# A change to a kernel

A Trainium2 kernel in Tile for eight cores. Each change is traced through the code before it is run; then its result is given, and at the end why.

## The reference

~~~python
import numpy as np
import jax
import jax.numpy as jnp
def _softmax(x, axis=-1):
    return jax.nn.softmax(x, axis=axis)
def _gelu(x):
    return jax.nn.gelu(x, approximate=True)
def _silu(x):
    return jax.nn.silu(x)
def _sigmoid(x):
    return jax.nn.sigmoid(x)
def _layernorm(x, axis=-1, eps=1e-05):
    m = jnp.mean(x, axis=axis, keepdims=True)
    v = jnp.var(x, axis=axis, keepdims=True)
    return (x - m) / jnp.sqrt(v + eps)
def _scatter_add(tgt, idx, src, axis=0):
    return tgt.at[idx].add(src)
def _segment_sum(src, seg, n):
    return jax.ops.segment_sum(src, seg, n)
kernel_name = 'mk_seq_postln_d1_jaxref_r4_426656'
def setup_float32(seed: int=0):
    np.random.seed(seed)
    _w = jnp.asarray
    def _L0_attn_setup():
        import jax, jax.numpy as jnp
        import numpy as np
        from jax import lax
        H = 16
        MB = 16
        LR = 1.0
        ROPE_BASE = 10000.0
        LN_EPS = 1e-05
        def _rotate_half(u):
            u1, u2 = jnp.split(u, 2, axis=-1)
            return jnp.concatenate([-u2, u1], axis=-1)
        key = jax.random.key(0)
        ks = jax.random.split(key, 4)
        B, S, D = (4, 1024, 512)
        x = jax.random.normal(ks[0], (B, S, D), dtype=jnp.float32)
        scale = 1.0 / np.sqrt(D)
        Wk = jax.random.normal(ks[1], (D, D), dtype=jnp.float32) * scale
        Wv = jax.random.normal(ks[2], (D, D), dtype=jnp.float32) * scale
        Wo = jax.random.normal(ks[3], (D, D), dtype=jnp.float32) * scale
        ln_gamma = jnp.ones((D,), dtype=jnp.float32)
        ln_beta = jnp.zeros((D,), dtype=jnp.float32)
        return {'x': x, 'Wk': Wk, 'Wv': Wv, 'Wo': Wo, 'ln_gamma': ln_gamma, 'ln_beta': ln_beta}
    _L0_attn_in = _L0_attn_setup()
    def _L0_ffn_setup():
        import jax, jax.numpy as jnp
        import numpy as np
        H = 512
        E = 8
        TOPK = 2
        I_MOE = 256
        I_SH = 1024
        def _silu_and_mul(gu):
            g, u = jnp.split(gu, 2, axis=-1)
            return jax.nn.silu(g) * u
        key = jax.random.key(0)
        ks = jax.random.split(key, 6)
        s = lambda *sh: 1.0 / np.sqrt(sh[-2])
        hidden_states = jax.random.normal(ks[0], (2, 256, H), dtype=jnp.float32)
        w_gate = jax.random.normal(ks[1], (H, E), dtype=jnp.float32) * (1.0 / np.sqrt(H))
        w_gate_up = jax.random.normal(ks[2], (E, H, 2 * I_MOE), dtype=jnp.float32) * (1.0 / np.sqrt(H))
        w_down = jax.random.normal(ks[3], (E, I_MOE, H), dtype=jnp.float32) * (1.0 / np.sqrt(I_MOE))
        w_sh_gate_up = jax.random.normal(ks[4], (H, 2 * I_SH), dtype=jnp.float32) * (1.0 / np.sqrt(H))
        w_sh_down = jax.random.normal(ks[5], (I_SH, H), dtype=jnp.float32) * (1.0 / np.sqrt(I_SH))
        return {'hidden_states': hidden_states, 'w_gate': w_gate, 'w_gate_up': w_gate_up, 'w_down': w_down, 'w_sh_gate_up': w_sh_gate_up, 'w_sh_down': w_sh_down}
    _L0_ffn_in = _L0_ffn_setup()
    _d = {'L0_attn_x': _L0_attn_in['x'], 'L0_attn_Wk': _L0_attn_in['Wk'], 'L0_attn_Wv': _L0_attn_in['Wv'], 'L0_attn_Wo': _L0_attn_in['Wo'], 'L0_attn_ln_gamma': _L0_attn_in['ln_gamma'], 'L0_attn_ln_beta': _L0_attn_in['ln_beta'], 'L0_ffn_w_gate': _L0_ffn_in['w_gate'], 'L0_ffn_w_gate_up': _L0_ffn_in['w_gate_up'], 'L0_ffn_w_down': _L0_ffn_in['w_down'], 'L0_ffn_w_sh_gate_up': _L0_ffn_in['w_sh_gate_up'], 'L0_ffn_w_sh_down': _L0_ffn_in['w_sh_down']}
    _x0 = _d['L0_attn_x']
    _d['L0_attn_x'] = jax.random.normal(jax.random.fold_in(jax.random.key(0), 1), (4, 512, 512), dtype=_x0.dtype)
    del _x0
    return _d
def reference_float32(L0_attn_x, L0_attn_Wk, L0_attn_Wv, L0_attn_Wo, L0_attn_ln_gamma, L0_attn_ln_beta, L0_ffn_w_gate, L0_ffn_w_gate_up, L0_ffn_w_down, L0_ffn_w_sh_gate_up, L0_ffn_w_sh_down):
    def _L0_attn_ref(x, Wk, Wv, Wo, ln_gamma, ln_beta):
        import jax, jax.numpy as jnp
        import numpy as np
        from jax import lax
        H = 16
        MB = 16
        LR = 1.0
        ROPE_BASE = 10000.0
        LN_EPS = 1e-05
        def _rotate_half(u):
            u1, u2 = jnp.split(u, 2, axis=-1)
            return jnp.concatenate([-u2, u1], axis=-1)
        B, S, Dm = x.shape
        Dh = Dm // H
        k = (x @ Wk.T).reshape(B, S, H, Dh).transpose(0, 2, 1, 3)
        v = (x @ Wv.T).reshape(B, S, H, Dh).transpose(0, 2, 1, 3)
        inv_freq = 1.0 / ROPE_BASE ** (jnp.arange(0, Dh, 2, dtype=jnp.float32) / Dh)
        t = jnp.arange(S, dtype=jnp.float32)
        freqs = t[:, None] * inv_freq[None, :]
        emb = jnp.concatenate([freqs, freqs], axis=-1)
        cos, sin = (jnp.cos(emb), jnp.sin(emb))
        k = k * cos + _rotate_half(k) * sin
        nmb = S // MB
        k_c = k.reshape(B, H, nmb, MB, Dh).transpose(2, 0, 1, 3, 4)
        v_c = v.reshape(B, H, nmb, MB, Dh).transpose(2, 0, 1, 3, 4)
        W0 = jnp.broadcast_to(jnp.eye(Dh, dtype=x.dtype), (B, H, Dh, Dh))
        inv_n = 2.0 / (MB * Dh)
        def step(W, kv):
            kc, vc = kv
            z = jnp.einsum('bhsd,bhde->bhse', kc, W)
            grad = jnp.einsum('bhsd,bhse->bhde', kc, (z - vc) * inv_n)
            return (W - LR * grad, z)
        _, zs = lax.scan(step, W0, (k_c, v_c))
        out = zs.transpose(1, 2, 0, 3, 4).reshape(B, H, S, Dh)
        out = out.transpose(0, 2, 1, 3).reshape(B, S, Dm)
        mu = jnp.mean(out, axis=-1, keepdims=True)
        var = jnp.var(out, axis=-1, keepdims=True)
        out = (out - mu) * lax.rsqrt(var + LN_EPS) * ln_gamma + ln_beta
        return out @ Wo.T
    def _L0_ffn_ref(hidden_states, w_gate, w_gate_up, w_down, w_sh_gate_up, w_sh_down):
        import jax, jax.numpy as jnp
        import numpy as np
        H = 512
        E = 8
        TOPK = 2
        I_MOE = 256
        I_SH = 1024
        def _silu_and_mul(gu):
            g, u = jnp.split(gu, 2, axis=-1)
            return jax.nn.silu(g) * u
        orig_shape = hidden_states.shape
        x = hidden_states.reshape(-1, orig_shape[-1])
        router_logits = x @ w_gate
        probs = jax.nn.softmax(router_logits, axis=-1)
        topk_w, topk_ids = jax.lax.top_k(probs, TOPK)
        topk_w = topk_w / jnp.sum(topk_w, axis=-1, keepdims=True)
        combine = jnp.sum(topk_w[..., None] * jax.nn.one_hot(topk_ids, E, dtype=x.dtype), axis=1)
        gu = jnp.einsum('th,ehf->etf', x, w_gate_up)
        act = _silu_and_mul(gu)
        eo = jnp.einsum('eti,eih->eth', act, w_down)
        routed = jnp.einsum('te,eth->th', combine, eo)
        shared = _silu_and_mul(x @ w_sh_gate_up) @ w_sh_down
        return (routed + shared).reshape(orig_shape)
    x = L0_attn_x
    x = _layernorm(x + _L0_attn_ref(x, L0_attn_Wk, L0_attn_Wv, L0_attn_Wo, L0_attn_ln_gamma, L0_attn_ln_beta), axis=-1)
    x = _layernorm(x + _L0_ffn_ref(x, L0_ffn_w_gate, L0_ffn_w_gate_up, L0_ffn_w_down, L0_ffn_w_sh_gate_up, L0_ffn_w_sh_down), axis=-1)
    return x
_drawn_inputs = setup_float32
def setup_float32(seed=0):
    import zlib
    import numpy as np
    out = dict(_drawn_inputs(seed))
    spreads = {'L0_attn_ln_gamma': (1.0, 0.2), 'L0_attn_ln_beta': (0.0, 0.1)}
    factors = {}
    for name, (base, spread) in spreads.items():
        noise = np.random.default_rng([zlib.crc32(name.encode()), seed]).standard_normal(out[name].shape)
        drawn = base * np.exp(spread * noise) if base else spread * noise
        out[name] = jnp.asarray(drawn.astype(out[name].dtype))
    for name, factor in factors.items():
        out[name] = (out[name] * factor).astype(out[name].dtype)
    return out
def setup_inputs():
    return {k: jnp.asarray(v).astype(jnp.bfloat16) for k, v in setup_float32(0).items()}
def reference(**inputs):
    out = reference_float32(**{k: v.astype(jnp.float32) for k, v in inputs.items()})
    return jax.tree.map(lambda v: v.astype(jnp.bfloat16), out)
~~~

## The kernel

This version passes the check below.

~~~python
import numpy as np
import ml_dtypes
from concourse import mybir, bass
from concourse.libnrt import PhysicalAddress, get_dma_mask_from_physical, logical_to_physical_core_id
BF = mybir.dt.bfloat16
HF = mybir.dt.float16
F32 = mybir.dt.float32
U32 = mybir.dt.uint32
ALU = mybir.AluOpType
ACTF = mybir.ActivationFunctionType
E = mybir.EngineType
ETA = 2.0 / (16 * 32)
EPS = 1e-5
NPRE = 4
WARM = 11
FILL = 10
GRP = [list(range(8))]
def input_shard_spec():
    return {"L0_attn_x": (("core_a", "core_b"), "hbm", None)}
def _tables():
    inv = 1.0 / 10000.0 ** (np.arange(0, 32, 2, dtype=np.float32) / 32)
    t = np.arange(512, dtype=np.float32)
    fr = t[:, None] * inv[None, :]
    emb = np.concatenate([fr, fr], -1)
    cos, sin = np.cos(emb), np.sin(emb)
    sin = np.concatenate([-sin[:, :16], sin[:, 16:]], -1)
    cs = np.stack([cos, sin], 1)
    tab = np.zeros((2, 128, 132), np.float16)
    for half in range(2):
        blk = cs[half * 256:(half + 1) * 256].reshape(2, 128, 2, 32).transpose(1, 0, 2, 3)
        tab[half, :, :128] = blk.reshape(128, 128)
        tab[half, :, 128] = half
    return tab
def kernel(tc, ins, outs):
    nc = tc.nc
    x_d = ins["L0_attn_x"][0]
    tab_d = nc.inline_tensor(_tables(), name="ropetab")
    SP, ACT, DVE, PE, POOL = nc.sync, nc.scalar, nc.vector, nc.tensor, nc.gpsimd
    with tc.tile_pool(name="drm", bufs=1, space=bass.MemoryType.DRAM) as drm, tc.sbuf_pool(name="cst", bufs=1) as cst, tc.sbuf_pool(name="att", bufs=1) as att, \
            tc.sbuf_pool(name="wrk", bufs=2) as wrk, tc.sbuf_pool(name="wts", bufs=1) as wts, \
            tc.psum_pool(name="psA", bufs=1) as psA, \
            tc.manual_schedule(engines={E.PE, E.DVE, E.Activation, E.Pool, E.SP}):
        x_sb = att.tile([128, 2, 512], BF, name="x_sb")
        w_in = {nm: att.tile([128, 4, 512], BF, name=nm) for nm in ("Wk",)}
        ident = cst.tile([128, 128], BF, name="ident_sb")
        ident_h = cst.tile([128, 128], HF, name="ident_h")
        tab = cst.tile([128, 132], HF, name="tab")
        flag = cst.tile([128, 1], F32, name="flag")
        gam = cst.tile([128, 4], BF, name="gam")
        bet = cst.tile([128, 4], BF, name="bet")
        wgate = cst.tile([128, 4, 8], BF, name="wgate")
        for t in range(2):
            SP.dma_start(out=x_sb[:, t], in_=x_d[t * 128:(t + 1) * 128, :])
        def load_w(nm):
            src = ins["L0_attn_" + nm].rearrange("(o p) d -> p o d", p=128)
            SP.dma_start(out=w_in[nm][:, 0:2], in_=src[:, 0:2])
            SP.dma_start(out=w_in[nm][:, 2:4], in_=src[:, 2:4])
        load_w("Wk")
        half = ACT.partition_id() % 2
        ACT.dma_start(out=tab[:], in_=tab_d[bass.ds(half, 1), :, :].rearrange("o p f -> (o p) f"))
        wT = {nm: att.tile([128, 4, 512], BF, name=nm + "T") for nm in ("Wk", "Wv", "Wo")}
        for k in range(4):
            SP.dma_start(out=wT["Wv"][:, k], in_=ins["L0_attn_Wv"][:, k * 128:(k + 1) * 128], transpose=True)
        with nc.allow_non_contiguous_dma(reason="tiny"):
            SP.dma_start(out=gam[:], in_=ins["L0_attn_ln_gamma"].rearrange("(k p) -> p k", p=128))
            SP.dma_start(out=bet[:], in_=ins["L0_attn_ln_beta"].rearrange("(k p) -> p k", p=128))
        SP.dma_start(out=wgate[:], in_=ins["L0_ffn_w_gate"].rearrange("(k p) e -> p k e", p=128))
        for k in range(4):
            SP.dma_start(out=wT["Wo"][:, k], in_=ins["L0_attn_Wo"][:, k * 128:(k + 1) * 128], transpose=True)
        m1 = flag[:]
        gus, dns, wdma = [], [], []
        sgu_d = ins["L0_ffn_w_sh_gate_up"].rearrange("(k p) (u n f) -> p n k u f", p=128, u=2, n=4)
        sdn_d = ins["L0_ffn_w_sh_down"].rearrange("(n k p) h -> p n k h", p=128, k=2)
        gu_d = ins["L0_ffn_w_gate_up"].rearrange("e (k p) (u f) -> p e k u f", p=128, u=2)
        dn_d = ins["L0_ffn_w_down"].rearrange("e (k p) h -> p e k h", p=128)
        for n in range(12):
            gus.append(wts.tile([128, 4, 2, 256], BF, name=f"gu{n}"))
            dns.append(wts.tile([128, 2, 512], BF, name=f"dn{n}"))
        def load_ffn(n):
            g, d = gus[n], dns[n]
            if n < 4:
                for k in range(4):
                    wdma.append(SP.dma_start(out=g[:, k], in_=sgu_d[:, n, k]))
                wdma.append(SP.dma_start(out=d[:], in_=sdn_d[:, n]))
            else:
                wdma.append(SP.dma_start(out=g[:].rearrange("p k u f -> p k (u f)"), in_=gu_d[:, n - 4].rearrange("p k u f -> p k (u f)")))
                wdma.append(SP.dma_start(out=d[:], in_=dn_d[:, n - 4]))
        for n in range(NPRE):
            load_ffn(n)
        ngx = [att.tile([128, 4, 4, 128], HF, name=f"ngx{t}") for t in range(2)]
        qx = [att.tile([128, 16, 4, 32], HF, name=f"qx{t}") for t in range(2)]
        edx = [att.tile([128, 3, 4, 128], HF, name=f"edx{t}") for t in range(2)]
        e6x = att.tile([128, 4, 128], HF, name="e6x")
        fx = att.tile([128, 4, 128], HF, name="fx")
        ux = att.tile([128, 4, 128], HF, name="ux")
        abx = att.tile([128, 4, 8, 128], HF, name="abx")
        winx = att.tile([128, 4, 128], HF, name="winx")
        n256 = cst.tile([128, 4, 128], HF, name="n256")
        mones = cst.tile([128, 128], HF, name="mones")
        idm = cst.tile([128, 128], HF, name="idm")
        pm = cst.tile([128, 2], HF, name="pm")
        pmb = cst.tile([128, 1], BF, name="pmb")
        epsc = cst.tile([128, 1], HF, name="epsc")
        cbd = drm.tile([2, 1024], BF, name="cbd")
        cbT = att.tile([8, 2, 128], BF, name="cbT")
        bg = cst.tile([128, 4, 128], BF, name="bg")
        mhalf = cst.tile([128, 1], F32, name="mhalf")
        gam32 = cst.tile([128, 4], F32, name="gam32")
        dum = cst.tile([128, 1], F32, name="dum")
        warm = att.tile([128, 512], BF, name="warm")
        DVE.memset(warm[:], 0.0)
        ioti = cst.tile([128, 128], F32, name="ioti")
        POOL.iota(ioti[:], pattern=[[1, 128]], base=0, channel_multiplier=-1, allow_small_or_imprecise_dtypes=True)
        DVE.memset(dum[:], 0.0)
        ACT.activation(dum[:], dum[:], ACTF.Silu)
        DVE.memset(mhalf[:], -0.5)
        DVE.tensor_scalar(ident[:], ioti[:], 0.0, None, op0=ALU.is_equal)
        DVE.tensor_copy(ident_h[:], ident[:])
        DVE.memset(ngx[0][:], 0.0)
        DVE.memset(ngx[1][:], 0.0)
        DVE.memset(abx[:, 2], 0.0)
        POOL.memset(edx[0][:], 0.0)
        POOL.memset(edx[1][:], 0.0)
        POOL.memset(qx[0][:], 0.0)
        POOL.tensor_scalar(n256[:], ident_h[:].unsqueeze(1).to_broadcast([128, 4, 128]), -256.0, None, op0=ALU.mult)
        POOL.memset(qx[1][:], 0.0)
        POOL.memset(abx[:, 0:2], 0.0)
        POOL.memset(mones[:], -1.0)
        POOL.memset(pm[:, 0:1], 1.0 / 512)
        POOL.memset(pm[:, 1:2], -1.0 / 512)
        POOL.memset(pmb[:], 1.0 / 512)
        POOL.memset(epsc[:], -EPS / 128)
        POOL.tensor_copy(flag[:], tab[:, 128:129])
        iot = cst.tile([128, 8], F32, name="iot")
        POOL.iota(iot[:], pattern=[[1, 8]], base=0, channel_multiplier=0, allow_small_or_imprecise_dtypes=True)
        om = cst.tile([128, 1], F32, name="om")
        POOL.tensor_scalar(om[:], m1, -1.0, 1.0, op0=ALU.mult, op1=ALU.add)
        POOL.tensor_scalar(idm[:], ident_h[:], om[:], None, op0=ALU.mult)
        rc = att.tile([128, 4, 32], F32, name="rc")
        wo_sb = att.tile([128, 4, 32], F32, name="wo_sb")
        got0 = wts.tile([128, 8, 512], BF, name="got0")
        got1 = wts.tile([128, 2, 8, 256], BF, name="got1")
        yo = att.tile([128, 2, 2, 256], BF, name="yo")
        pools = {"s": psA}
        def bank(nm, dt=F32, tag="s"):
            return pools[tag].tile([128, 512], dt, name=nm, tag=tag, bufs=4)
        def copy(eng, out, in_):
            if eng is ACT:
                return ACT.copy(out, in_)
            return eng.tensor_copy(out, in_)
        def g4(ap, k=4):
            return ap.rearrange("p (k i) -> p k i", k=k)
        def apart(insts):
            for n1, i1 in enumerate(insts):
                for i0 in insts[:n1]:
                    if i0.ins.engine != i1.ins.engine:
                        tc.declare_no_dep(i1.ins, i0.ins, reason="different quadrants")
        p = bank("warmp")
        for i in range(WARM):
            PE.matmul(p[:, 0:256], lhsT=warm[:, 0:128], rhs=warm[:, 0:256], start=True, stop=True)
        xT = att.tile([128, 4, 256], BF, name="xT")
        for t in range(2):
            p = bank(f"xTp{t}", BF)
            for k in range(4):
                PE.transpose(p[:, k * 128:(k + 1) * 128], x_sb[:, t, k * 128:(k + 1) * 128], ident[:])
            copy(DVE if t == 0 else ACT, xT[:, :, t * 128:(t + 1) * 128], g4(p[:]))
        def w_transpose(nm, o, eng):
            p = bank(f"{nm}p{o}", BF, "s")
            for k in range(4):
                PE.transpose(p[:, k * 128:(k + 1) * 128], w_in[nm][:, o, k * 128:(k + 1) * 128], ident[:])
            copy(eng, wT[nm][:, :, o * 128:(o + 1) * 128], g4(p[:]))
        def proj_part(p, nm, t, o):
            for k in range(4):
                PE.matmul(p[:, o * 128:(o + 1) * 128], lhsT=xT[:, k, t * 128:(t + 1) * 128], rhs=wT[nm][:, k, o * 128:(o + 1) * 128], start=(k == 0), stop=(k == 3))
        def proj(nm, t):
            p = bank(f"{nm}ps{t}")
            for k in range(4):
                PE.matmul(p[:], lhsT=xT[:, k, t * 128:(t + 1) * 128], rhs=wT[nm][:, k, :], start=(k == 0), stop=(k == 3))
            return p
        kv = [att.tile([128, 2, 512], HF, name=f"kv{t}") for t in range(2)]
        kT = [att.tile([128, 4, 128], HF, name=f"kT{t}") for t in range(2)]
        def rope(t, src, h0=0, nh=16):
            t1 = wrk.tile([128, 16, 32], HF, name="t1")
            t2 = wrk.tile([128, 16, 2, 16], HF, name="t2")
            cosb = tab[:, t * 64:t * 64 + 32].unsqueeze(1).to_broadcast([128, nh, 32])
            s1 = tab[:, t * 64 + 32:t * 64 + 48].unsqueeze(1).to_broadcast([128, nh, 16])
            s2 = tab[:, t * 64 + 48:t * 64 + 64].unsqueeze(1).to_broadcast([128, nh, 16])
            pv = src.rearrange("p (h a i) -> p h a i", h=nh, a=2)
            DVE.tensor_mul(t2[:, 0:nh, 0], pv[:, :, 1], s1)
            DVE.tensor_mul(t2[:, 0:nh, 1], pv[:, :, 0], s2)
            DVE.tensor_mul(t1[:, 0:nh], src.rearrange("p (h d) -> p h d", h=nh), cosb)
            DVE.tensor_add(kv[t][:, 0, h0 * 32:(h0 + nh) * 32], t1[:, 0:nh].rearrange("p h d -> p (h d)"), t2[:, 0:nh].rearrange("p h a i -> p (h a i)"))
        def kT_tr(t, eng):
            p = bank(f"kTp{t}", HF)
            for g in range(4):
                PE.transpose(p[:, g * 128:(g + 1) * 128], kv[t][:, 0, g * 128:(g + 1) * 128], ident_h[:])
            copy(eng, kT[t][:], g4(p[:]))
        def gram(t):
            gq = gpool.tile([128, 4, 4, 128], F32, name=f"gq{t}", tag="q")
            for g in range(4):
                for j in range(4):
                    kh = kT[t][32 * j:32 * j + 32, g, :]
                    PE.matmul(gq[:, j, g], lhsT=kh, rhs=kh, start=True, stop=True)
            return gq
        def gram_evac(t, gq, engs):
            ii = []
            for a in range(4):
                blk = (slice(32 * a, 32 * a + 16), slice(None), slice(None), slice(32 * a + 16, 32 * a + 32))
                if engs[a] is DVE:
                    ii.append(DVE.tensor_scalar(ngx[t][blk], gq[blk], ETA, None, op0=ALU.mult))
                else:
                    ii.append(ACT.mul(ngx[t][blk], gq[blk], ETA))
            apart(ii)
        gctx = tc.psum_pool(name="psG", bufs=1)
        gpool = gctx.__enter__()
        w_transpose("Wk", 0, DVE)
        w_transpose("Wk", 1, ACT)
        w_transpose("Wk", 2, DVE)
        kraw = wrk.tile([128, 2, 512], HF, name="kraw", bufs=1)
        kp0 = [bank(f"kp0{i}") for i in range(2)]
        def k0_part(o):
            for k in range(4):
                PE.matmul(kp0[o // 2][:, (o % 2) * 128:(o % 2) * 128 + 128], lhsT=xT[:, k, 0:128], rhs=wT["Wk"][:, k, o * 128:(o + 1) * 128], start=(k == 0), stop=(k == 3))
        w_transpose("Wk", 3, DVE)
        k0_part(0)
        k0_part(1)
        ACT.copy(kraw[:, 0, 0:256], kp0[0][:, 0:256])
        rope(0, kraw[:, 0, 0:256], 0, 8)
        k0_part(2)
        k0_part(3)
        ACT.copy(kraw[:, 0, 256:512], kp0[1][:, 0:256])
        rope(0, kraw[:, 0, 256:512], 8, 8)
        kp1 = proj("Wk", 1)
        ACT.copy(kraw[:, 1], kp1[:])
        rope(1, kraw[:, 1])
        bbx = [att.tile([128, 2, 8, 128], HF, name=f"bbx{i}", tag=("Wk", "WkT")[i]) for i in range(2)]
        POOL.memset(bbx[0][:], 0.0)
        POOL.tensor_copy(gam32[:], gam[:])
        vp0 = bank("vp0")
        def v0_part(k):
            PE.matmul(vp0[:], lhsT=xT[:, k, 0:128], rhs=wT["Wv"][:, k, :], start=(k == 0), stop=(k == 3))
        for k in range(3):
            v0_part(k)
        kT_tr(0, ACT)
        v0_part(3)
        gq0 = gram(0)
        ACT.copy(kv[0][:, 1], vp0[:])
        gram_evac(0, gq0, (DVE, DVE, ACT, ACT))
        kT_tr(1, DVE)
        vp1 = bank("vp1")
        def v1_part(k):
            PE.matmul(vp1[:], lhsT=xT[:, k, 128:256], rhs=wT["Wv"][:, k, :], start=(k == 0), stop=(k == 3))
        v1_part(0)
        v1_part(1)
        p_sb = [att.tile([128, 512], HF, name=f"p_sb{t}") for t in range(2)]
        r_sb = [att.tile([128, 512], HF, name=f"r_sb{t}") for t in range(2)]
        def pq(t, evac=True):
            ps = []
            for hh in range(2):
                p = bank(f"pq{t}{hh}")
                for h8 in range(8):
                    h = hh * 8 + h8
                    g, j = divmod(h, 4)
                    PE.matmul(p[:, h8 * 64:(h8 + 1) * 64].rearrange("p (u d) -> p u d", u=2), lhsT=ngx[t][:, j, g, :],
                              rhs=kv[t][:, :, h * 32:(h + 1) * 32], start=True, stop=True)
                ps.append(p)
            if evac:
                pq_out(t, ps)
            return ps
        def pq_out(t, ps, engs=(DVE, ACT)):
            for hh, p in enumerate(ps):
                pv = p[:].rearrange("p (h u d) -> p h u d", u=2, d=32)
                sl = slice(hh * 256, hh * 256 + 256)
                def hd(ap):
                    return ap[:, sl].rearrange("p (h d) -> p h d", d=32)
                if engs[0]:
                    DVE.tensor_sub(hd(p_sb[t]), hd(kv[t][:, 0]), pv[:, :, 0])
                if engs[1]:
                    ACT.copy(hd(r_sb[t]), pv[:, :, 1])
        pq_mm = pq(0, False)
        pq_out(0, pq_mm, (DVE, None))
        gq1 = gram(1)
        v1_part(2)
        v1_part(3)
        gram_evac(1, gq1, (ACT, DVE, DVE, ACT))
        DVE.tensor_copy(bg[:, :, 0:64], bet[:].unsqueeze(2).to_broadcast([128, 4, 64]))
        DVE.tensor_scalar(bg[:, :, 64:128], gam[:].unsqueeze(2).to_broadcast([128, 4, 64]), 1.0 / 512, None, op0=ALU.mult)
        ACT.copy(kv[1][:, 1], vp1[:])
        pq_out(0, pq_mm, (None, ACT))
        gctx.__exit__(None, None, None)
        bctx = tc.psum_pool(name="psB", bufs=1)
        pools["b"] = bctx.__enter__()
        def q_out(t, engs):
            for a in range(4):
                rows = slice(32 * a, 32 * a + 32)
                if engs[a] is None:
                    continue
                engs[a].tensor_sub(qx[t][rows, :, a, :], kv[t][rows, 1, :].rearrange("p (h d) -> p h d", d=32), r_sb[t][rows, :].rearrange("p (h d) -> p h d", d=32))
        def a_mats(t):
            aq = pools["b"].tile([128, 4, 4, 128], F32, name=f"aq{t}", tag="q", bufs=1)
            PE.matmul(aq[:, 0].rearrange("p g i -> p (g i)"), lhsT=ident_h[:], rhs=n256[:].rearrange("p g i -> p (g i)"), start=True, stop=False)
            for a in (1, 2, 3, 0):
                rows = slice(32 * a, 32 * a + 32)
                for g in range(4):
                    gs = slice(g * 128, g * 128 + 128)
                    kk, pp = kv[t][rows, 0, gs], p_sb[t][rows, gs]
                    if a == 0:
                        PE.matmul(aq[:, 0, g], lhsT=kk, rhs=pp, start=False, stop=(g == 3))
                    else:
                        PE.matmul(aq[:, a, g], lhsT=pp, rhs=kk, start=True, stop=True)
            return aq
        def scaled(eng, dst, src, c):
            if eng is ACT:
                return ACT.mul(dst, src, c)
            return eng.tensor_scalar(dst, src, c, None, op0=ALU.mult)
        def quads(dst, src, c, engs):
            ii = []
            for j in range(4):
                q = slice(32 * j, 32 * j + 32)
                ii.append(scaled(engs[j], dst[q, ..., q], src[q, ..., q], c))
            apart(ii)
            return ii
        sa = att.tile([128, 3, 8, 32], HF, name="sa")
        sb = att.tile([128, 4, 8, 32], HF, name="sb")
        bb = att.tile([128, 4, 8, 32], HF, name="bb")
        def a_evac(t, aq, engs, engs0):
            i3 = quads(edx[t][:], aq[:, 1:4], -ETA, engs)
            ii = []
            for j in range(4):
                q = slice(32 * j, 32 * j + 32)
                ii.append(scaled(engs0[j], sa[q, 0, t * 4:t * 4 + 4], aq[q, 0, :, q], -ETA))
            apart(ii)
            for i0 in ii:
                for i1 in i3:
                    if i0.ins.engine != i1.ins.engine:
                        tc.declare_no_dep(i0.ins, i1.ins, reason="different banks")
        bqs = {}
        def b_mats(t):
            p = bank(f"bq{t}", F32, "z" if t else "s")
            for g in range(4):
                for j in range(4):
                    h = g * 4 + j
                    PE.matmul(p[32 * j:32 * j + 32, g * 128:(g + 1) * 128], lhsT=kv[t][:, 0, h * 32:(h + 1) * 32],
                              rhs=qx[t][:, h].rearrange("p a d -> p (a d)"), start=True, stop=True)
            bqs[t] = p
        def b_evac(t):
            v = bqs[t][:].rearrange("p (g a d) -> p a g d", g=4, a=4)
            ACT.mul(sb[:, 0, t * 4:t * 4 + 4], v[:, 0], ETA)
            ACT.mul(bb[:, 1:4, t * 4:t * 4 + 4], v[:, 1:4], ETA)
        def expand(dst, src, engs):
            for j in range(4):
                if engs[j] is None:
                    continue
                copy(engs[j], dst[32 * j:32 * j + 32, ..., 32 * j:32 * j + 32], src[32 * j:32 * j + 32])
        pT = att.tile([128, 4, 256], HF, name="pT")
        def pT_out(t):
            ACT.copy(pT[:, :, t * 128:(t + 1) * 128], g4(pTp[:, t]))
        V4 = (DVE, DVE, DVE, DVE)
        flat = "p g i -> p (g i)"
        def fill(n):
            p = bank("fill")
            for _ in range(n):
                PE.matmul(p[:, 0:256], lhsT=warm[:, 0:128], rhs=warm[:, 0:256], start=True, stop=True)
        aq0 = a_mats(0)
        q_out(0, (POOL, POOL, None, None))
        pq_mm = pq(1, False)
        a_evac(0, aq0, (DVE, ACT, ACT, ACT), (DVE, DVE, ACT, ACT))
        pq_out(1, pq_mm)
        bwp = bank("bw")
        for k in range(4):
            PE.matmul(bwp[:], lhsT=bg[:, k], rhs=wT["Wo"][:, k, :], start=(k == 0), stop=(k == 3))
        q_out(0, (None, None, DVE, DVE))
        q_out(1, (POOL, None, None, None))
        POOL.memset(bbx[1][:], 0.0)
        POOL.memset(abx[:, 3, 0:4], 0.0)
        POOL.memset(winx[:], 0.0)
        aq1 = a_mats(1)
        q_out(1, (None, DVE, None, None))
        b_mats(0)
        a_evac(1, aq1, (DVE, DVE, ACT, ACT), (DVE, ACT, ACT, ACT))
        pTp = pools["s"].tile([128, 2, 512], HF, name="pTp", tag="s", bufs=4)
        for t in range(2):
            for g in range(4):
                PE.transpose(pTp[:, t, g * 128:(g + 1) * 128], p_sb[t][:, g * 128:(g + 1) * 128], ident_h[:])
        fill(3)
        q_out(1, (None, None, DVE, DVE))
        b_evac(0)
        bctx.__exit__(None, None, None)
        bctx = tc.psum_pool(name="psZ", bufs=1)
        pools["z"] = bctx.__enter__()
        woG = att.tile([128, 4, 512], HF, name="woG", tag="Wv")
        xb = att.tile([128, 2, 512], F32, name="xb", tag="Wo")
        bw = wrk.tile([128, 512], HF, name="bw", bufs=1)
        wom = wrk.tile([128, 512], HF, name="wom", bufs=1)
        def scale(k, eng=DVE):
            if eng is ACT:
                ACT.mul(woG[:, k], wT["Wo"][:, k], gam32[:, k:k + 1])
            else:
                eng.tensor_scalar(woG[:, k], wT["Wo"][:, k], gam32[:, k:k + 1], None, op0=ALU.mult)
        def center(k, eng=DVE):
            eng.tensor_sub(woG[:, k], woG[:, k], wom[:])
        xsT = att.tile([128, 4, 256], HF, name="xsT")
        xpT = att.tile([128, 4, 128], HF, name="xpT")
        def xT_mm(t):
            p = bank(f"xsp{t}")
            for g in range(4):
                for a in range(4):
                    c0 = t * 128 + a * 32
                    PE.matmul(p[:, g * 128 + a * 32:g * 128 + a * 32 + 32], lhsT=(ident_h[:] if a == 0 else abx[:, a - 1, t * 4 + g, :]),
                              rhs=pT[:, g, c0:c0 + 32], start=True, stop=True)
            return p
        s4a = att.tile([128, 4, 32], HF, name="s4a")
        a_ps, b_ps = {}, {}
        def cha(s):
            pa = a_ps[s] = bank(f"cha{s}")
            na = 8 if s < 3 else 4
            PE.matmul(pa[:, 0:na * 32], lhsT=ident_h[:], rhs=sa[:, s - 1, 0:na].rearrange(flat), start=True, stop=False)
            for i in range(na):
                PE.matmul(pa[:, i * 32:i * 32 + 32], lhsT=edx[i // 4][:, s - 1, i % 4, :], rhs=sa[:, s - 1, i], start=False, stop=(i == na - 1))
        def a_out(s):
            ACT.copy(sa[:, s], g4(a_ps[s][:, 0:256], 8)) if s < 3 else ACT.copy(s4a[:], g4(a_ps[s][:, 0:128]))
        def chb(s):
            pb = b_ps[s] = bank(f"chb{s}")
            if s > 1:
                PE.matmul(pb[:, 0:256], lhsT=ident_h[:], rhs=bb[:, s].rearrange(flat), start=True, stop=False)
            PE.matmul(pb[:, 0:256], lhsT=ident_h[:], rhs=sb[:, s - 1].rearrange(flat), start=(s == 1), stop=False)
            for i in range(8):
                PE.matmul(pb[:, i * 32:i * 32 + 32], lhsT=edx[i // 4][:, s - 1, i % 4, :], rhs=sb[:, s - 1, i], start=False, stop=(i == 7 and s > 1))
            if s == 1:
                PE.matmul(pb[:, 0:256], lhsT=ident_h[:], rhs=bb[:, s].rearrange(flat), start=False, stop=True)
        def b_out(s):
            ACT.copy(sb[:, s], g4(b_ps[s][:, 0:256], 8))
        p6 = bank("e6t", HF, "z")
        for g in range(4):
            PE.transpose(p6[:, g * 128:(g + 1) * 128], edx[1][:, 1, g], ident_h[:])
        copy(DVE, e6x[:], g4(p6[:]))
        cha(1)
        a_out(1)
        b_mats(1)
        b_evac(1)
        DVE.tensor_copy(wom[:], bwp[:])
        pf = bank("fp", F32, "z")
        PE.matmul(pf[:], lhsT=ident_h[:], rhs=edx[1][:, 2].rearrange(flat), start=True, stop=False)
        PE.matmul(pf[:], lhsT=ident_h[:], rhs=edx[1][:, 1].rearrange(flat), start=False, stop=False)
        for g in range(4):
            PE.matmul(pf[:, g * 128:(g + 1) * 128], lhsT=e6x[:, g, :], rhs=edx[1][:, 2, g, :], start=False, stop=(g == 3))
        expand(abx[:, 1], sa[:, 1], V4)
        expand(abx[:, 0], sa[:, 0], (POOL,) * 4)
        expand(bbx[0][:, 0], sb[:, 0], (POOL,) * 4)
        chb(1)
        pT_out(0)
        copy(DVE, fx[:], g4(pf[:]))
        scale(0)
        b_out(1)
        pT_out(1)
        pu = bank("uup", F32, "z")
        for g in range(4):
            gs = slice(g * 128, g * 128 + 128)
            PE.matmul(pu[:, gs], lhsT=abx[:, 1, 4 + g, :], rhs=ident_h[:], start=(g == 0), stop=False)
        chb(2)
        cha(2)
        for g in range(4):
            gs = slice(g * 128, g * 128 + 128)
            PE.matmul(pu[:, gs], lhsT=abx[:, 1, 4 + g, :], rhs=fx[:, g, :], start=False, stop=(g == 3))
        expand(bbx[0][:, 1], sb[:, 1], V4)
        scale(1)
        b_out(2)
        a_out(2)
        copy(ACT, ux[:], g4(pu[:]))
        chb(3)
        cha(3)
        b_out(3)
        a_out(3)
        expand(abx[:, 2], sa[:, 2], V4)
        px1 = xT_mm(1)
        copy(ACT, xpT[:], g4(px1[:]))
        scale(3, ACT)
        DVE.tensor_copy(bw[0:64], wom[0:64])
        DVE.tensor_copy(bw[64:128], wom[0:64])
        expand(bbx[1][:, 0], sb[:, 2], (POOL, POOL, POOL, None))
        p = bank("wout")
        pv = g4(p[:, 0:128])
        for g in range(4):
            PE.matmul(pv[:, g], lhsT=ux[:, g, :], rhs=s4a[:, g], start=(g == 0), stop=False)
        for g in range(4):
            PE.matmul(pv[:, g], lhsT=ux[:, g, :], rhs=sb[:, 3, g], start=False, stop=(g == 3))
        wout_i = DVE.tensor_add(wo_sb[:], pv, sb[:, 3, 4:8])
        npre = len(wdma)
        for n in range(NPRE, 8):
            load_ffn(n)
        for w in wdma[npre:]:
            tc.add_manual_dep(w.ins, wout_i.ins.name, mybir.DependencyInfo(mybir.DependencyClass.Sync, mybir.DependencyReason.DATA), reason="throttle")
        with tc.collective(replica_groups=GRP, shared_outs=[rc[:], got0[:], got1[:]], sems=4) as cc:
            for arm in tc.SwitchCoreId([E.Pool], n=128):
                base = arm.logical - arm.logical % 8
                peer = PhysicalAddress.from_phys(logical_to_physical_core_id(base + (arm.logical % 8 ^ 1)))
                cc.remote_dma(rc[:], wo_sb[:], remote_sem=cc.sems[0], pid=peer.pnc, routing_id=peer.rid,
                              dma_engine_mask=get_dma_mask_from_physical(arm.pa.phys, peer.phys))
            POOL.tensor_add(xb[:, 0], x_sb[:, 0], bw[:])
            expand(abx[:, 3, 0:4], s4a[:], V4)
            expand(bbx[1][:, 1, 0:4], sb[:, 3, 0:4], V4)
            expand(bbx[1][:, 0], sb[:, 2], (None, None, None, DVE))
            DVE.tensor_copy(wom[0:64], wom[64:128])
            scale(2)
            zb = [[bank(f"zb{t}{hf}", F32, "z") for hf in range(2)] for t in range(2)]
            def zcol(t, g):
                return zb[t][g // 2][:, (g % 2) * 128:(g % 2) * 128 + 128]
            for t in range(2):
                for g in range(4):
                    PE.matmul(zcol(t, g), lhsT=r_sb[t][:, g * 128:(g + 1) * 128], rhs=ident_h[:], start=(g % 2 == 0), stop=False)
            px0 = xT_mm(0)
            copy(ACT, xsT[:, :, 0:128], g4(px0[:]))
            pxs = bank("xsp")
            for g in range(4):
                PE.matmul(pxs[:, g * 128:(g + 1) * 128], lhsT=abx[:, 3, g, :], rhs=xpT[:, g, :], start=True, stop=True)
            copy(ACT, xsT[:, :, 128:256], g4(pxs[:]))
            for t in range(2):
                for g in range(4):
                    for a in range(1, 4):
                        PE.matmul(zcol(t, g)[:, 32 * a:32 * a + 32], lhsT=bbx[(a - 1) // 2][:, (a - 1) % 2, t * 4 + g, :],
                                  rhs=pT[:, g, t * 128 + a * 32:t * 128 + a * 32 + 32], start=False, stop=False)
            for hf in range(2):
                PE.matmul(g4(zb[0][hf][:, 0:256], 2), lhsT=idm[:], rhs=xsT[:, 2 * hf:2 * hf + 2, 0:128], start=False, stop=False)
            for g in range(4):
                PE.matmul(zcol(1, g), lhsT=bbx[1][:, 1, g, :], rhs=xpT[:, g, :], start=False, stop=False)
            for hf in range(2):
                PE.matmul(g4(zb[1][hf][:, 0:256], 2), lhsT=idm[:], rhs=xsT[:, 2 * hf:2 * hf + 2, 128:256], start=False, stop=False)
            center(3, POOL)
            center(2, POOL)
            cc.wait_inc(cc.sems[0], 16, acquire=[rc[:]])
            for q_, eng in enumerate((DVE, DVE, ACT, ACT)):
                q = slice(32 * q_, 32 * q_ + 32)
                if eng is ACT:
                    ACT.mul(winx[q, :, q], rc[q], m1[q])
                else:
                    DVE.tensor_scalar(winx[q, :, q], rc[q], m1[q], None, op0=ALU.mult)
            center(0)
            zT = att.tile([128, 4, 256], HF, name="zT")
            hs16 = att.tile([128, 2, 512], HF, name="hs16")
            x2T = att.tile([128, 4, 256], HF, name="x2T")
            cbx = att.tile([128, 2, 8, 128], BF, name="cbx", tag="WvT")
            res = [{}, {}]
            def z_mm(t):
                for g in range(4):
                    PE.matmul(zcol(t, g), lhsT=winx[:, g, :], rhs=xsT[:, g, t * 128:(t + 1) * 128], start=False, stop=(g % 2 == 1))
            def rstd(v, nm):
                rs = wrk.tile([128, 1], F32, name=nm)
                DVE.tensor_scalar(rs[:], v, EPS, None, op0=ALU.add)
                POOL.tensor_tensor(rs[:], rs[:], mhalf[:], op=ALU.pow)
                return rs
            def z_out(t):
                zsq = wrk.tile([128, 4, 128], BF, name="zsq")
                for hf in range(2):
                    eng = DVE if t == 0 and hf == 0 else ACT
                    copy(eng, zT[:, 2 * hf:2 * hf + 2, t * 128:(t + 1) * 128], g4(zb[t][hf][:, 0:256], 2))
                    if t == 0:
                        zh = zT[:, 2 * hf:2 * hf + 2, 0:128]
                        if eng is ACT:
                            ACT.activation(zsq[:, 2:4], zh, ACTF.Square)
                        else:
                            DVE.tensor_mul(zsq[:, 0:2], zh, zh)
                res[t]["zsq"] = zsq
            def z_stat(t):
                p = bank(f"zst{t}")
                for k in range(4):
                    PE.matmul(p[:, 0:2], lhsT=zT[:, k, t * 128:(t + 1) * 128], rhs=pm[:], start=(k == 0), stop=False)
                PE.matmul(p[:, 2:3], lhsT=mones[:], rhs=epsc[:], start=False, stop=False)
                for k in range(4):
                    PE.matmul(p[:, 2:3], lhsT=res[t]["zsq"][:, k, :], rhs=pmb[:], start=False, stop=(k == 3))
                res[t]["zst"] = p
            def z_rs(t):
                p = res[t]["zst"]
                rs = wrk.tile([128, 1], F32, name="zrs")
                DVE.tensor_scalar(rs[:], p[:, 0:1], p[:, 1:2], p[:, 2:3], op0=ALU.mult, op1=ALU.add)
                POOL.tensor_tensor(rs[:], rs[:], mhalf[:], op=ALU.pow)
                res[t]["zrs"] = rs
            def wo_mm(t):
                p = bank(f"wops{t}")
                for k in range(4):
                    if k == 1:
                        z_stat(t)
                    PE.matmul(p[:], lhsT=zT[:, k, t * 128:(t + 1) * 128], rhs=woG[:, k, :], start=(k == 0), stop=(k == 3))
                res[t]["wops"] = p
            def hs_out(t, h):
                if h == 0:
                    res[t]["sq"] = wrk.tile([128, 2, 256], BF, name="sq")
                    res[t]["ss"] = wrk.tile([128, 4], F32, name="ss")
                sq, ss = res[t]["sq"], res[t]["ss"]
                sl = slice(h * 256, h * 256 + 256)
                DVE.scalar_tensor_tensor(hs16[:, t, sl], res[t]["wops"][:, sl], res[t]["zrs"][:], xb[:, t, sl], op0=ALU.mult, op1=ALU.add, accum_out=ss[:, 2 + h:3 + h])
                ACT.activation(sq[:, h], hs16[:, t, sl], ACTF.Square, scale=512 ** -0.5, accum_out=ss[:, h:h + 1])
            def hs_stats(t):
                ss = res[t]["ss"]
                mm = wrk.tile([128, 2], F32, name="mm")
                DVE.tensor_scalar(mm[:, 0:1], ss[:, 2:3], ss[:, 3:4], -1.0 / 512, op0=ALU.add, op1=ALU.mult)
                DVE.scalar_tensor_tensor(mm[:, 1:2], mm[:, 0:1], mm[:, 0:1], ss[:, 0:1], op0=ALU.mult, op1=ALU.subtract)
                rs = wrk.tile([128, 1], F32, name="hrs")
                DVE.tensor_scalar(rs[:], ss[:, 1:2], mm[:, 1:2], EPS, op0=ALU.subtract, op1=ALU.add)
                POOL.tensor_tensor(rs[:], rs[:], mhalf[:], op=ALU.pow)
                res[t]["mm"], res[t]["h"] = mm, rs
            def x2_diag(t):
                DVE.tensor_scalar(hs16[:, t], hs16[:, t], res[t]["mm"][:, 0:1], None, op0=ALU.add)
                dd = wrk.tile([128, 128], HF, name="dd")
                DVE.tensor_scalar(dd[:], ident_h[:], res[t]["h"][:], None, op0=ALU.mult)
                res[t]["dd"] = dd
            def x2_tr(t):
                ps = [bank(f"x2Tp{t}{hf}") for hf in range(2)]
                dd = res[t]["dd"]
                for hf in range(2):
                    for k in range(2):
                        PE.matmul(ps[hf][:, k * 128:k * 128 + 128], lhsT=hs16[:, t, (hf * 2 + k) * 128:(hf * 2 + k) * 128 + 128], rhs=dd[:], start=True, stop=True)
                for hf in range(2):
                    copy((DVE, ACT)[hf], x2T[:, hf * 2:hf * 2 + 2, t * 128:(t + 1) * 128], g4(ps[hf][:, 0:256], 2))
            def router_a(t):
                p = bank(f"lg{t}")
                for k in range(4):
                    PE.matmul(p[:, 0:8], lhsT=x2T[:, k, t * 128:(t + 1) * 128], rhs=wgate[:, k, :], start=(k == 0), stop=(k == 3))
                lg = wrk.tile([128, 8], F32, name="lg")
                DVE.tensor_copy(lg[:], p[:, 0:8])
                m8 = wrk.tile([128, 8], F32, name="m8")
                i8 = wrk.tile([128, 8], U32, name="i8")
                DVE.max(m8[:], lg[:])
                DVE.max_index(i8[:], m8[:], lg[:])
                if8 = wrk.tile([128, 2], F32, name="if8")
                dl = wrk.tile([128, 1], F32, name="dl")
                DVE.tensor_sub(dl[:], m8[:, 1:2], m8[:, 0:1])
                th = wrk.tile([128, 1], F32, name="th")
                ACT.activation(th[:], dl[:], ACTF.Tanh, scale=0.5)
                DVE.tensor_copy(if8[:], i8[:, 0:2])
                res[t]["r"] = (th, if8)
            def router_b(t):
                th, if8 = res[t]["r"]
                w12 = wrk.tile([128, 2], F32, name="w12")
                DVE.tensor_scalar(w12[:, 0:1], th[:], -0.5, 0.5, op0=ALU.mult, op1=ALU.add)
                DVE.tensor_scalar(w12[:, 1:2], th[:], 0.5, 0.5, op0=ALU.mult, op1=ALU.add)
                c1 = wrk.tile([128, 8], F32, name="c1")
                c2 = wrk.tile([128, 8], F32, name="c2")
                cb = wrk.tile([128, 8], BF, name="cb")
                DVE.tensor_scalar(c1[:], iot[:], if8[:, 0:1], w12[:, 0:1], op0=ALU.is_equal, op1=ALU.mult)
                DVE.tensor_scalar(c2[:], iot[:], if8[:, 1:2], w12[:, 1:2], op0=ALU.is_equal, op1=ALU.mult)
                DVE.tensor_add(cb[:], c1[:], c2[:])
                res[t]["cb"] = cb
            def router_c(t):
                p = bank(f"cbp{t}")
                PE.matmul(p[0:8, 0:128], lhsT=res[t]["cb"][:], rhs=ident[:], start=True, stop=True)
                ACT.copy(cbT[:, t], p[0:8, 0:128])
                SP.dma_start(out=cbd[t].rearrange("(e i) -> e i", e=8), in_=cbT[:, t])
                SP.dma_start(out=cbx[:, t].rearrange("p e i -> p (e i)"), in_=cbd[t:t + 1, :].to_broadcast([128, 1024]))
            z_mm(0)
            z_mm(1)
            z_out(0)
            z_out(1)
            center(1)
            wo_mm(0)
            z_rs(0)
            POOL.tensor_add(xb[:, 1], x_sb[:, 1], bw[:])
            z1 = zT[:, :, 128:256]
            DVE.tensor_mul(res[1]["zsq"][:], z1, z1)
            hs_out(0, 0)
            hs_out(0, 1)
            wo_mm(1)
            z_rs(1)
            hs_stats(0)
            fill(FILL)
            x2_diag(0)
            hs_out(1, 0)
            x2_tr(0)
            hs_out(1, 1)
            hs_stats(1)
            acc = [[bank(f"acc{i}", F32, "z") for i in range(3)]]
            acc = [[(acc[0][0][:], slice(0, 512))], [(acc[0][1][:, 0:256], slice(0, 256)), (acc[0][2][:, 0:256], slice(256, 512))]]
            def gate_up(t, n):
                pv = bank("gup")[:].rearrange("p (u f i) -> p u f i", u=2, f=2)
                for u in range(2):
                    for f in range(2):
                        for k in range(4):
                            PE.matmul(pv[:, u, f], lhsT=gus[n][:, k, u, f * 128:(f + 1) * 128], rhs=x2T[:, k, t * 128:(t + 1) * 128], start=(k == 0), stop=(k == 3))
                sl = wrk.tile([128, 2, 128], BF, name="sl")
                a = wrk.tile([128, 2, 128], BF, name="ac", bufs=5)
                ACT.activation(sl[:], pv[:, 0], ACTF.Silu)
                DVE.tensor_mul(a[:], pv[:, 1], sl[:])
                if n >= 4:
                    a2 = wrk.tile([128, 2, 128], BF, name="ac2", bufs=5)
                    DVE.tensor_mul(a2[:], a[:], cbx[:, t, n - 4, :].unsqueeze(1).to_broadcast([128, 2, 128]))
                    a = a2
                return a
            def resid(t):
                for ap, sl in acc[t]:
                    PE.matmul(ap, lhsT=res[t]["dd"][:], rhs=hs16[:, t, sl], start=True, stop=False)
            def down(t, n, a):
                for ap, sl in acc[t]:
                    for k in range(2):
                        PE.matmul(ap, lhsT=a[:, k, :], rhs=dns[n][:, k, sl], start=False, stop=(n == 11 and k == 1))
            def finish_a(t):
                stt = wrk.tile([128, 2, 6], F32, name="yst")
                mv = wrk.tile([128, 2], F32, name="ymv")
                m = len(acc[t])
                for i, (ap, sl) in enumerate(acc[t]):
                    DVE.bn_stats(stt[:, i], ap)
                DVE.bn_aggr(mv[:], stt[:, 0:m].rearrange("p m s -> p (m s)"))
                res[t]["ymv"] = mv
                res[t]["yrs"] = rstd(mv[:, 1:2], "yrs")
            def finish_b(t):
                mv, rs = res[t]["ymv"], res[t]["yrs"]
                outp = [yo[:, t, 0], yo[:, t, 1]] if t else [yo[:, t].rearrange("p h i -> p (h i)")]
                if t == 0:
                    DVE.tensor_scalar(outp[0], acc[0][0][0], mv[:, 0:1], rs[:], op0=ALU.subtract, op1=ALU.mult)
                else:
                    for (ap, sl), dst in zip(acc[1], outp):
                        DVE.tensor_scalar(dst, ap, mv[:, 0:1], rs[:], op0=ALU.subtract, op1=ALU.mult)
                for arm in tc.SwitchCoreId([E.Pool], n=128):
                    base = arm.logical - arm.logical % 8
                    r = arm.logical % 8
                    r0 = PhysicalAddress.from_phys(logical_to_physical_core_id(base))
                    for h, src in enumerate(outp):
                        cc.remote_dma(got1[:, h, r] if t else got0[:, r], src, remote_sem=cc.sems[1 + t + h], pid=r0.pnc, routing_id=r0.rid,
                                      dma_engine_mask=get_dma_mask_from_physical(arm.pa.phys, r0.phys))
                    if r == 0:
                        for h in range(len(outp)):
                            cc.wait_inc(cc.sems[1 + t + h], 4 * 16 + 4 * 8, acquire=[got1[:, h] if t else got0[:]])
            steps = [(0, n) for n in range(4)] + [(1, n) for n in range(4)] + [(0, n) for n in range(4, 12)] + [(1, n) for n in range(4, 12)]
            acts = {}
            for i, (t, n) in enumerate(steps):
                acts[t, n] = gate_up(t, n)
                if i == 0:
                    x2_diag(1)
                    router_a(0)
                elif i == 1:
                    x2_tr(1)
                    router_b(0)
                elif i == 2:
                    router_a(1)
                elif i == 3:
                    router_c(0)
                    load_ffn(8)
                    load_ffn(9)
                elif i == 4:
                    router_b(1)
                elif i == 5:
                    router_c(1)
                    load_ffn(10)
                    load_ffn(11)
                if n == 0:
                    resid(t)
                if i > 2:
                    down(*steps[i - 3], acts.pop(steps[i - 3]))
                if (t, n) == (1, 6):
                    finish_a(0)
                if (t, n) == (1, 7):
                    finish_b(0)
            down(1, 9, acts[1, 9])
            down(1, 10, acts[1, 10])
            down(1, 11, acts[1, 11])
            finish_a(1)
            finish_b(1)
        bctx.__exit__(None, None, None)
        of = outs[0].rearrange("b s d -> (b s) d").rearrange("(r t p) d -> p t r d", r=8, t=2)
        pieces = [(of[:, 0], got0[:])] + [(of[:, 1, :, h * 256:(h + 1) * 256], got1[:, h]) for h in range(2)]
        for o_ap, g_ap in pieces:
            for arm in tc.SwitchCoreId([E.SP], n=128):
                if arm.logical % 8 == 0:
                    SP.dma_start(out=o_ap, in_=g_ap)
~~~

## The check

Each version is built for the chip and then run in the instruction-level simulator with its race detector on. The run must end, and the outputs must be finite and agree with the reference within bounds. A version can fail by a data race, a semaphore race, a deadlock, NaN or inf, wrong values, a read of memory that it has not written, or a refusal by the build. The simulator fills memory that was never written with NaN and refuses most reads of bytes that still belong to an earlier tile. Tile gives a tile its slot at its first write; tiles of one tag take their slots in the order in which the code first writes them, while other ready work may be reordered; a deadlock over slots is found when the kernel is built.

## Change 1, to the kernel above

~~~diff
--- before.py
+++ after.py
@@ -521,14 +521,10 @@
                                   rhs=pT[:, g, t * 128 + a * 32:t * 128 + a * 32 + 32], start=False, stop=False)
             for hf in range(2):
                 PE.matmul(g4(zb[0][hf][:, 0:256], 2), lhsT=idm[:], rhs=xsT[:, 2 * hf:2 * hf + 2, 0:128], start=False, stop=False)
-            for g in range(4):
-                PE.matmul(zcol(1, g), lhsT=bbx[1][:, 1, g, :], rhs=xpT[:, g, :], start=False, stop=False)
-            for hf in range(2):
-                PE.matmul(g4(zb[1][hf][:, 0:256], 2), lhsT=idm[:], rhs=xsT[:, 2 * hf:2 * hf + 2, 128:256], start=False, stop=False)
-            center(3, POOL)
+            center(1, POOL)
             center(2, POOL)
             cc.wait_inc(cc.sems[0], 16, acquire=[rc[:]])
-            for q_, eng in enumerate((DVE, DVE, ACT, ACT)):
+            for q_, eng in enumerate((DVE, DVE, DVE, ACT)):
                 q = slice(32 * q_, 32 * q_ + 32)
                 if eng is ACT:
                     ACT.mul(winx[q, :, q], rc[q], m1[q])
@@ -585,10 +581,11 @@
                 if h == 0:
                     res[t]["sq"] = wrk.tile([128, 2, 256], BF, name="sq")
                     res[t]["ss"] = wrk.tile([128, 4], F32, name="ss")
-                sq, ss = res[t]["sq"], res[t]["ss"]
+                ss = res[t]["ss"]
                 sl = slice(h * 256, h * 256 + 256)
                 DVE.scalar_tensor_tensor(hs16[:, t, sl], res[t]["wops"][:, sl], res[t]["zrs"][:], xb[:, t, sl], op0=ALU.mult, op1=ALU.add, accum_out=ss[:, 2 + h:3 + h])
-                ACT.activation(sq[:, h], hs16[:, t, sl], ACTF.Square, scale=512 ** -0.5, accum_out=ss[:, h:h + 1])
+            def hs_sq(t, h):
+                ACT.activation(res[t]["sq"][:, h], hs16[:, t, h * 256:h * 256 + 256], ACTF.Square, scale=512 ** -0.5, accum_out=res[t]["ss"][:, h:h + 1])
             def hs_stats(t):
                 ss = res[t]["ss"]
                 mm = wrk.tile([128, 2], F32, name="mm")
@@ -647,17 +644,23 @@
                 SP.dma_start(out=cbd[t].rearrange("(e i) -> e i", e=8), in_=cbT[:, t])
                 SP.dma_start(out=cbx[:, t].rearrange("p e i -> p (e i)"), in_=cbd[t:t + 1, :].to_broadcast([128, 1024]))
             z_mm(0)
+            for g in range(4):
+                PE.matmul(zcol(1, g), lhsT=bbx[1][:, 1, g, :], rhs=xpT[:, g, :], start=False, stop=False)
+            for hf in range(2):
+                PE.matmul(g4(zb[1][hf][:, 0:256], 2), lhsT=idm[:], rhs=xsT[:, 2 * hf:2 * hf + 2, 128:256], start=False, stop=False)
             z_mm(1)
             z_out(0)
             z_out(1)
-            center(1)
             wo_mm(0)
             z_rs(0)
+            center(3)
             POOL.tensor_add(xb[:, 1], x_sb[:, 1], bw[:])
             z1 = zT[:, :, 128:256]
             DVE.tensor_mul(res[1]["zsq"][:], z1, z1)
             hs_out(0, 0)
+            hs_sq(0, 0)
             hs_out(0, 1)
+            hs_sq(0, 1)
             wo_mm(1)
             z_rs(1)
             hs_stats(0)
@@ -665,7 +668,9 @@
             x2_diag(0)
             hs_out(1, 0)
             x2_tr(0)
+            hs_sq(1, 0)
             hs_out(1, 1)
+            hs_sq(1, 1)
             hs_stats(1)
             acc = [[bank(f"acc{i}", F32, "z") for i in range(3)]]
             acc = [[(acc[0][0][:], slice(0, 512))], [(acc[0][1][:, 0:256], slice(0, 256)), (acc[0][2][:, 0:256], slice(256, 512))]]
@@ -728,10 +733,9 @@
                 elif i == 1:
                     x2_tr(1)
                     router_b(0)
-                elif i == 2:
-                    router_a(1)
                 elif i == 3:
                     router_c(0)
+                    router_a(1)
                     load_ffn(8)
                     load_ffn(9)
                 elif i == 4:
~~~

### Trace

1. The hunks, in order.
 - Tail of the zb block: the four `zcol(1, g)` matmuls with `bbx[1][:, 1]` and the two `idm` matmuls into `zb[1]` leave this place. `center(3, POOL)` becomes `center(1, POOL)`. The third quadrant of `winx` goes from ACT to DVE.
 - `hs_out` loses its Square; a new `hs_sq(t, h)` holds it (tiles `sq`, `ss`, `hs16`).
 - After `z_mm(0)` the removed zb[1] matmuls appear. The DVE `center(1)` before `wo_mm(0)` goes; `center(3)` on DVE appears after `z_rs(0)`. `hs_sq(0, 0)` and `hs_sq(0, 1)` follow their `hs_out`.
 - `hs_sq(1, 0)` follows `x2_tr(0)`; `hs_sq(1, 1)` follows `hs_out(1, 1)`.
 - `router_a(1)` moves from trip i = 2 to i = 3, behind `router_c(0)` (tag "s", tiles `lg`, `m8`, `i8`, `if8`, `dl`, `th`).

2. The zb[1] matmuls. Does `z_mm(0)` ahead of them disturb the accumulation? `zcol(t, g)` is `zb[t][g // 2]`, and the four tiles are four separate banks of tag "z". `z_mm(0)` writes only zb[0], with `start=False`. In zb[1] the one clearing write per bank remains the `r_sb` matmul with `start=(g % 2 == 0)`, g = 0 and g = 2; g = 1 and 3 find clear bits and overwrite. This is the Trainium skill's PSUM idiom of one `first_mm` per bank with disjoint columns. The later writes add, and `z_mm(1)` still comes last with `stop=(g % 2 == 1)`. `z_out(1)` is written after `z_mm(1)`.

3. Operands of those matmuls. `bbx[1][:, 1, 0:4]` is written by `expand(bbx[1][:, 1, 0:4], sb[:, 3, 0:4], V4)` over an earlier memset; `xpT` by ACT after `xT_mm(1)`; `xsT[..., 128:256]` by ACT from `pxs`. All precede the new place, and none shares a tag with a later tile: `cbx` takes tag "WvT", while `bbx` takes "Wk" and "WkT". The PE queue now waits for `winx` before these six, but `winx` needs `rc`, `m1` and its memset only, none of them from these matmuls. No cycle arises.

4. `winx`. The third trip is `DVE.tensor_scalar(winx[64:96, :, 64:96], rc[64:96], m1[64:96], ...)`. The input, pointer scalar and output start at partition 64; `m1` is `flag`, F32, SBUF. The instruction is the same one already issued for quadrants 0 and 1. `cc.wait_inc(cc.sems[0], 16, acquire=[rc[:]])` stands before it in the text and names `rc`. Legal and ordered.

5. `center(1, POOL)`. It runs `POOL.tensor_sub(woG[:, 1], woG[:, 1], wom[:])`, all SBUF. `scale(1)` wrote `woG[:, 1]` on DVE much earlier, and `DVE.tensor_copy(wom[0:64], wom[64:128])` precedes. Pool then does `center(2)`, whose `scale(2)` stands on DVE before. Those DVE instructions wait on nothing that Pool issues later. Closed; `woG[:, 1]` is centered before `wo_mm(0)` in the text.

6. `center(3)`. Which version of `woG[:, 3]` does each reader get? Text order is now: `scale(3, ACT)` writes gam·Wo^T; `z_mm`, `z_out`; `wo_mm(0)`; `z_rs(0)`; `center(3)`; later `wo_mm(1)`. In `wo_mm(0)` the trip k = 3 is `PE.matmul(p[:], lhsT=zT[:, 3, 0:128], rhs=woG[:, 3, :], ..., stop=True)`. It is written ahead of `center(3)`, so the dependency is a write after a read: the DVE subtraction waits for that matmul. It therefore reads the block without the subtraction on every schedule. No race and no deadlock: PE does not wait for `center(3)` until `wo_mm(1)`. `wo_mm(1)` reads all four blocks centered.

7. Is the subtraction needed in tile 0? `bg[:, :, 64:128]` is gam/512, so rows 64 to 127 of `bwp`, and after the copy all rows of `wom`, hold wom_j = (1/512)·sum_d gam_d·Wo[j, d]. With all four blocks centered, z·woG gives sum_d (z_d − mu)·gam_d·Wo[j, d]: this is the only place where the mean is removed from the product. `z_rs` yields only the scale factor, and `xb` adds x and the beta term. Without block 3, tile 0 keeps an extra term (sum of z over channels 384 to 511)·wom_j·rstd.

8. Size of that term. Wo has standard deviation 1/sqrt(512), so wom_j is about 1/512, near 0.002. A sum of 128 normalised values is about 11 for a typical token. The extra term is about 0.022 per element on `hs`, whose parts x and attention output are each about 1. After the first layer norm that is about 1.5 percent of every row in tile 0 of every core, with tails to about three times that in tokens with a large block sum. The final layer norm removes a mean over j only, and wom_j is not constant over j, so it survives.

9. Does the router amplify it? The logits shift by about 0.015 for a row in tile 0. With eight experts, a gap between second and third place smaller than that occurs for something like one or two percent of tokens; `DVE.max_index` then picks another expert, and that row moves by about 0.2. Among 1024 tile-0 rows this is some ten to twenty rows. The bounds of the check are not printed, so whether this total exceeds them is a judgement of magnitude.

10. `hs_sq`. `res[t]["sq"]` and `res[t]["ss"]` are made at h == 0 in `hs_out`, before each `hs_sq`. `ss[:, 0:2]` is written by ACT before `hs_stats(t)` reads it: for t = 1, `hs_sq(1, 0)` and `hs_sq(1, 1)` both stand before `hs_stats(1)`. `hs16[:, 1]` is read by the Squares before `x2_diag(1)` overwrites it, and `hs16[:, 0]` before `x2_diag(0)`. On ACT the copy in `x2_tr(0)` now precedes `hs_sq(1, 0)`; it needs `dd` of t = 0, whose chain `hs_stats(0)`, `x2_diag(0)` needs only the t = 0 Squares, which come earlier. No cycle.

11. `router_a(1)` at i = 3. Bank order in tag "s" is gup2, gup3, cbp0, lg1, gup4: four slots, each with a reader issued in the same trip. cbp0 is emptied by `ACT.copy(cbT[:, t], ...)` before the ACT Tanh of t = 1. `x2T[..., 128:256]` comes from `x2_tr(1)` at i = 1. `router_b(1)` at i = 4 finds `res[1]["r"]` set, and `router_c(1)` at i = 5 follows. With two buffers, the t = 1 tiles take the second slots. Closed.

12. Weighing. Everything orders and builds; the one fault is step 6, certain on every schedule: tile 0 multiplies by an uncentered fourth block, and finite rows come out shifted by one to several percent, with some routing changes. The doubt is only in how loose the bounds are. The forecast is wrong values.

Verdict before the run: it gives wrong values (chance of passing: 27 in 100).

### Result

The version gave wrong values.

~~~text
AssertionError: relative error 2.480474e-02 > 2e-2
assert 0.02480474199058956 < 0.02
~~~

## Trying a fix

Step 6 of the trace found this fault. The relative error of 2.480474e-02 against the bound 2e-2 fits `wo_mm(0)` reading `woG[:, 3]` before `center(3)`. The subtraction has to stand ahead of `wo_mm(0)`; the DVE place that `center(1)` left is free.

~~~diff
--- before.py
+++ after.py
@@ -652,7 +652,7 @@
             z_out(0)
             z_out(1)
+            center(3)
             wo_mm(0)
             z_rs(0)
-            center(3)
             POOL.tensor_add(xb[:, 1], x_sb[:, 1], bw[:])
             z1 = zT[:, :, 128:256]
~~~

`wo_mm(0)` and `wo_mm(1)` now both read four centered blocks: 1 and 2 from Pool, 0 and 3 from DVE. `center(3)` needs only `scale(3, ACT)` and the finished `wom`, so no cycle arises, and no tile or bank is added. The moved zb[1] matmuls, `hs_sq` and `router_a(1)` keep their order. What remains is a second fault hidden behind the wrong values, or a margin under 2e-2 that is not printed; both look unlikely. Chance of passing: 94 in 100.

The patched version passed the check.

The run confirms that centering `woG[:, 3]` ahead of `wo_mm(0)` brings the output within the bound; the patched version was not run on a chip. The patch cures the fault. It gives up only the later place of `center(3)`, behind `z_rs(0)`, where the subtraction had to wait for the k = 3 trip of `wo_mm(0)`; now that trip waits for the subtraction. A DVE place beside `center(0)` would also do. The other moved hunks ran only together, so none is proven alone.

## Why change 1 failed

Tile orders by the accesses in the written order: a reader gets the last write that stands before it, and a later write waits for that reader. The rule comes from Tile's tracking of reads and writes, applied to `woG[:, 3]`. Before the change `center(3, POOL)` and `center(1)` both stood ahead of `wo_mm(0)`, so each matmul of both tiles read a centered block. A chip would compute the same wrong product (not run), since the order is enforced rather than raced.

The trace in hindsight. The forecast was right. Step 6 decided it, and step 7 says why the missing subtraction matters. Step 8's size, about 1.5 percent, and step 9's ten to twenty rerouted rows are estimates that no run separates; the message gives only the total. Step 9 left the bound open, and the message settles it at 2e-2. The patched version keeps every other hunk of the change and passes, so steps 2 to 5, 10 and 11, which cleared those hunks, agree with the run.

Step 11's order in tag "s", "gup2, gup3, cbp0, lg1, gup4", holds: the two `x2Tp1` banks come at i = 1, ahead of that list, and each bank in it has its reader in the same trip.

To carry over. When an in-place update of a weight block is moved past one of several matmuls that read it, check for each reader which version the written order gives it; Tile will faithfully order the wrong one.
